# A change to a kernel

A Trainium2 kernel in raw Bass for eight cores. Each change is traced through the code before it is run; then its result is given, and at the end why.

## The inputs

From the reference program:

~~~python
kernel_name = 'mk_early_fusion_d2_tok_img768_r4_0912c6'
~~~

The reference program's inputs, by name, type and shape, before any split over the cores:

~~~text
x: float32 [32, 3, 64, 64]
txt: float32 [32, 77, 192]
L0_tok_W: float32 [192, 768]
L0_tok_b: float32 [192]
L0_attn_qkv_weight: float32 [576, 192]
L0_attn_qkv_bias: float32 [576]
L0_attn_proj_weight: float32 [192, 192]
L0_attn_proj_bias: float32 [192]
L0_ffn_gate_w: float32 [8, 192]
L0_ffn_shared_gate: float32 [2, 768, 192]
L0_ffn_shared_up: float32 [2, 768, 192]
L0_ffn_shared_down: float32 [2, 192, 768]
L0_ffn_routed_gate: float32 [8, 768, 192]
L0_ffn_routed_up: float32 [8, 768, 192]
L0_ffn_routed_down: float32 [8, 192, 768]
L1_attn_W_in: float32 [192, 1548]
L1_attn_conv_w: float32 [4, 1548]
L1_attn_theta_raw: float32 [1, 1, 12, 64, 1]
L1_attn_w_int_raw: float32 [1, 1, 6, 2, 64, 1]
L1_attn_decay_slopes: float32 [12]
L1_attn_score_scale: float32 [12]
L1_attn_score_bias: float32 [12]
L1_attn_phase_scale: float32 [12]
L1_attn_gated_norm_weight: float32 [1536]
L1_attn_W_readout: float32 [12, 128, 384]
L1_attn_W_gate: float32 [192, 1536]
L1_attn_W_out: float32 [2304, 192]
L1_ffn_ln1_g: float32 [192]
L1_ffn_ln1_b: float32 [192]
L1_ffn_qkv_w: float32 [576, 192]
L1_ffn_proj_w: float32 [192, 192]
L1_ffn_proj_b: float32 [192]
L1_ffn_ln2_g: float32 [192]
L1_ffn_ln2_b: float32 [192]
L1_ffn_gate_w: float32 [8, 192]
L1_ffn_gate_b: float32 [8]
L1_ffn_w1: float32 [8, 768, 192]
L1_ffn_b1: float32 [8, 768]
L1_ffn_w2: float32 [8, 192, 768]
L1_ffn_b2: float32 [8, 192]
~~~

## The kernel

This version passes the check below. Parts that the changes do not touch are left out, as marked.

~~~python
from contextlib import ExitStack, contextmanager
import numpy as np
import concourse.bass as bass
from concourse import mybir
F32 = mybir.dt.float32
BF16 = mybir.dt.bfloat16
I32 = mybir.dt.int32
ALU = mybir.AluOpType
ACT = mybir.ActivationFunctionType
X = mybir.AxisListType.X
NCORES = 8
BALL, NP_, NTXT, D = 32, 16, 77, 192
B = BALL // NCORES
L = NP_ + NTXT
T = B * L
TP = 124
TPG = 3
SPG = 4
GT = TP * TPG
G = T // GT
NTILE = T // TP
D1 = D - 128
KP = 768
HEADS, HD = 12, 16
HID, NE = 768, 8
IC = HID // 128
assert GT == SPG * L and G * GT == T and G == 1
class Core:
    def __init__(self, nc, ctx):
# ... lines 30 to 33 left out
        self.x0 = self.sb(ctx, "x0", [128, T])
        self.x1 = self.sb(ctx, "x1", [128, T])
# ... lines 36 to 42 left out
        self.kbd = self.sb(ctx, "kbd", [128, HEADS // 4, SPG, 4, L])
        self.vo = self.sb(ctx, "vo", [L, SPG, HEADS, HD + 1])
        self.PS = ctx.enter_context(nc.psum_tensor("PS", [128, 8, 512], F32))
    def sb(self, ctx, name, shape, dt=F32):
        return ctx.enter_context(self.nc.sbuf_tensor(name, shape, dt))
    def keep_busy(self, pe, count, bank=7):
        unit = self.ident[:, :].bitcast(BF16)
        for _ in range(count):
            pe.matmul(self.PS[:, bank, 0:256], unit[:, 0:128], unit[:, :], start=True, stop=True)
# ... lines 52 to 75 left out
def embed(k, a, loads, mw, aw):
    nc = k.nc
    KC = KP // 128
    with k.phase() as ctx:
# ... lines 80 to 114 left out
        n_text = len([1 for q in range(B) for _ in rows_of(q * L + NP_, NTXT)])
# ... lines 116 to 121 left out
        with nc.Block() as block:
            @block.sync
            def _(sp):
                txt = a["txt"].rearrange("b l d -> (b l) d").rearrange("(p t) d -> p t d", t=NTT)
                def text(g):
                    at = slice(edges[g], edges[g + 1])
# ... lines 128 to 136 left out
                for q in range(B):
                    for row, p, t, n in rows_of(q * L + NP_, NTXT):
# ... lines 139 to 143 left out
                for q in range(B):
                    for row, p, t, n in rows_of(q * L, NP_):
# ... lines 146 to 148 left out
            def _(po):
                po.memset(k.kbd[:, :, :, :, :], 0.0)
                for u in range(SPG):
                    po.memset(k.vo[:, u, :, HD:HD + 1], 1.0)
            @block.vector
            def _(v):
# ... lines 155 to 157 left out
                v.memset(k.x1[D1:128, :], 0.0).then_inc(consts, 1)
                v.wait_ge(consts, 4)
                v.memset(k.x1[D1:D1 + 1, :], 1.0)
# ... lines 161 to 181 left out
                def largest(g):
# ... lines 183 to 186 left out
                    while hi - lo > 1:
                        h = (hi - lo) // 2
                        top = size_of(g, slice(hi - h, hi))
                        ins = v.tensor_tensor(top, top, size_of(g, slice(lo, lo + h)), ALU.max)
# ... lines 191 to 197 left out
                def largest_weight(c, n):
                    v.wait_ge(weight_in[c], 16)
                    v.tensor_reduce(k.wmax[0:n, c:c + 1], (aw.w0, aw.w1)[c][0:n, :], X, ALU.max, apply_absolute_value=True)
# ... lines 201 to 227 left out
            def _(pe):
# ... lines 229 to 242 left out
                turn(0, tok[0:TTP, NTT - 1, :], TTP, slice(0, TTP))
# ... lines 244 to 248 left out
                turn(1, mag[:, NPT - 1, :], 128, slice(TTP, TTP + 128)).then_inc(turned, 1)
                k.keep_busy(pe, 14, 0)
            @block.scalar
            def _(act):
# ... lines 253 to 258 left out
                def sizes(g):
                    lo, hi, p = groups[g]
                    act.wait_ge(rs_ready[g], 1)
                    for x in range(lo, hi):
                        at = x - lo if g == IMAGE else x
                        act.activation(size_of(g, slice(at, at + 1))[:, 0, :], tok[0:p, x, :], ACT.Abs,
                                       scale=rs[0:p, x:x + 1], bias=nb[0:p, x:x + 1]).then_inc(normed[g], 1)
# ... lines 266 to 270 left out
                for m in range(NPT):
                    act.wait_ge(mm, m + 1)
                    act.activation(tok[:, NTT + m, :], k.PS[:, m, 0:D], ACT.Copy).then_inc(ev, 1)
# ... lines 274 to 277 left out
                act.activation(k.x0[:, :], k.PS[:, 6, 0:GT], ACT.Copy)
                act.activation(k.x1[0:D1, :], k.PS[0:D1, 7, 0:GT], ACT.Copy)
                act.preload_act_table_set("natural_log_exp_and_others")
class Spread:
# ... lines 282 to 284 left out
    def sums(self, v, src, t):
        return v.bn_stats(self.st[:, t * 6:(t + 1) * 6], src[:, t * D:(t + 1) * D])
# ... lines 287 to 297 left out
class Norm:
    def __init__(self, k, ctx, tag, src, xt, keep=None, gain=None, spread=None, column=None, again=False):
        self.k, self.src, self.xt, self.keep, self.gain = k, src, xt, keep, gain
# ... lines 301 to 322 left out
    def vector(self, v, wait=None):
        mv, src = self.mv, self.src
        if not self.known:
            for t in range(NTILE):
                if wait is not None:
                    v.wait_ge(wait, t + 1)
                self.spread.sums(v, src, t).then_inc(self.stats, 1)
# ... lines 330 to 335 left out
        for t in range(NTILE):
            dst = self.xt[:, t, :] if self.keep is None else self.keep[:, t * D:(t + 1) * D]
            v.tensor_scalar(dst, src[:, t * D:(t + 1) * D], mv[:, t * 2:t * 2 + 1],
# ... lines 339 to 348 left out
    def root(self, act):
# ... lines 350 to 352 left out
        if self.again:
            act.activation(self.sd[:, :], var, ACT.Sqrt, scale=1.0 + 1e-5, bias=self.k.eps10[0:TP, :]).then_inc(self.sd_ready, 1)
            return
        act.activation(self.sd[:, :], var, ACT.Sqrt, bias=self.k.eps5[0:TP, :]).then_inc(self.sd_ready, 1)
    def rows_a(self, act):
# ... lines 358 to 361 left out
        if self.gain:
            act.activation(k.x0[:, :], k.PS[:, 0, 0:GT], ACT.Identity, scale=gb[:, 0:1], bias=gb[:, 1:2]).then_inc(self.x0_ready, 1)
        else:
            act.activation(k.x0[:, :], k.PS[:, 0, 0:GT], ACT.Copy).then_inc(self.x0_ready, 1)
    def rows_b(self, v):
# ... lines 367 to 370 left out
        if self.gain:
            v.tensor_scalar(k.x1[0:D1, :], k.PS[0:D1, 1, 0:GT], gb[0:D1, 2:3], gb[0:D1, 3:4], ALU.mult, ALU.add).then_inc(self.x1_ready, 1)
        else:
            v.tensor_copy(k.x1[0:D1, :], k.PS[0:D1, 1, 0:GT]).then_inc(self.x1_ready, 1)
# ... lines 375 to 377 left out
class AttentionWeights:
    def __init__(self, k, ctx, tag, w, proj, home=None):
        cols = w.shape[1]
        if home is None:
            home = [k.sb(ctx, tag + n, [128, cols + D]) for n in ("wp0", "wp1")]
        self.w0, self.p0 = home[0][:, 0:cols], home[0][:, cols:cols + D]
        self.w1, self.p1 = home[1][:, 0:cols], home[1][:, cols:cols + D]
        self.loads = [(self.w0[:, :], w[0:128, :]), (self.w1[:, :], w[128:256, :]), (self.p0[:, :], proj[0:128, :]),
                      (self.p1[:, :], proj[128:256, :])]
        self.w_in = nc_sem(k, tag + "w_in")
    def load(self, sp):
        for dst, src in self.loads:
            sp.dma_start(dst, src).then_inc(self.w_in, 16)
def attention(k, tag, resid, aw, spread, smooth=False, sync_work=None, pool_work=None, twice=None, twice_column=None):
# ... lines 392 to 406 stand in the diff
        rz = k.sb(ctx, tag + "rz", [L, 2, HEADS])
        o = k.sb(ctx, tag + "o", [L, 2, HEADS, HD])
        oT0 = k.sb(ctx, tag + "oT0", [128, GT])
        oT1 = k.sb(ctx, tag + "oT1", [128, GT])
        sm = k.sb(ctx, tag + "sm", [128, 16])
        outer = inner = None
        if twice:
            rows = qT[0:TP, 0:2, :].rearrange("p a n -> p (a n)")[:, 0:NTILE * D].rearrange("p (t d) -> p t d", d=D)
# ... lines 415 to 430 stand in the diff
            return k.PS[0:L, OB[u // 2], (u % 2) * D:(u % 2 + 1) * D]
        def result_of(u):
            return k.PS[0:L, OB[u % 2], 0:HEADS * VA]
        with nc.Block() as block:
            @block.sync
            def _(sp):
                if inner:
                    inner.load(sp)
                if sync_work:
# ... lines 440 to 445 stand in the diff
                po.wait_ge(s["ones_set"], 1)
                if pool_work:
                    if smooth:
                        po.wait_ge(s["smoothed"], 4)
                    pool_work(po)
            @block.vector
            def _(v):
                if inner:
                    inner.vector(v)
# ... lines 455 to 457 left out
                if smooth:
# ... lines 459 to 469 left out
                    for c, n in enumerate((128, D1)):
                        v.tensor_scalar(sm[0:n, 12 + c:13 + c].bitcast(I32), sm[0:n, 10 + c:11 + c].bitcast(I32),
                                        -8388608, None, ALU.bitwise_and).then_inc(s["smooth_cs"], 1)
                    v.wait_ge(s["smooth_cs"], 4)
                    for c, n in enumerate((128, D1)):
                        v.reciprocal(sm[0:n, 14 + c:15 + c], sm[0:n, 12 + c:13 + c]).then_inc(s["smooth_inv"], 1)
                    v.wait_ge(s["smooth_inv"], 2)
                    for part in (slice(0, EARLY), slice(EARLY, WC)):
                        for c, (ww, n) in enumerate(((w0, 128), (w1, D1))):
# ... lines 479 to 489 stand in the diff
                    v.wait_ge(s["s_mm"], n + 1)
                    v.tensor_reduce(mx[:, h, :], scores_of(n), X, ALU.max).then_inc(s["mx_ready"], 1)
                    v.wait_ge(s["mx_ready"], n + 1)
                    after(v, "p_turned", n - RING + 1)
                    v.tensor_tensor(P[:, h, :, :], scores_of(n), mx[:, h, :].unsqueeze(2).to_broadcast([L, 4, L]),
                                    ALU.subtract).then_inc(s["s_free"], 1)
                def keep_v(u):
                    v.wait_ge(s["v_mm"], 2 * (u // 2 + 1))
                    v.tensor_copy(vo[:, u, :, 0:HD], values_of(u).rearrange("p (h d) -> p h d", d=HD)).then_inc(s["v_ev"], 1)
                def normalise(u):
                    h = u % 2
                    v.wait_ge(s["o_mm"], NC * (u + 1))
                    oo = result_of(u).rearrange("p (h d) -> p h d", d=VA)
                    v.reciprocal(rz[:, h, :], oo[:, :, HD]).then_inc(s["rz_ready"], 1)
                    v.wait_ge(s["rz_ready"], u + 1)
# ... lines 505 to 512 stand in the diff
                    shift(n)
                    if n >= 5 and n % NC == 2:
                        normalise(n // NC - 1)
                normalise(SPG - 1)
                if outer:
                    v.wait_ge(outer.xt_ready, NTILE)
                for j in range(TPG):
                    v.wait_ge(s["y_mm"], j + 1)
                    r = resid[:, j * D:(j + 1) * D]
                    v.tensor_tensor(r, k.PS[0:TP, SB[j], 0:D], r, ALU.add).then_inc(s["y_added"], 1)
# ... lines 523 to 527 left out
            def _(act):
# ... lines 529 to 532 left out
                if smooth:
                    for c, n in enumerate((128, D1)):
                        for q, src in ((0, k.gmax), (2, k.wmax)):
                            act.activation(sm[0:n, 4 + q + c:5 + q + c], src[0:n, c:c + 1], ACT.Ln).then_inc(s["smooth_ln"], 1)
                    act.wait_ge(s["smooth_sum"], 4)
                    for c, n in enumerate((128, D1)):
                        act.activation(sm[0:n, 10 + c:11 + c], sm[0:n, 8 + c:9 + c], ACT.Exp).then_inc(s["smooth_exp"], 1)
                    act.wait_ge(s["smooth_inv"], 2)
                    for c, (xx, n) in enumerate(((k.x0, 128), (k.x1, D1))):
                        act.activation(xx[0:n, :], xx[0:n, :], ACT.Copy, scale=sm[0:n, 14 + c:15 + c]).then_inc(s["x_smoothed"], 1)
# ... lines 543 to 557 stand in the diff
                    p = P[:, n % RING, :, :]
                    act.activation(p, p, ACT.Exp, scale=float(HD) ** -0.5).then_inc(s["p_ready"], 1)
                def turned_p(n):
                    act.wait_ge(s["p_turned"], n + 1)
                    after(act, "o_mm", n - RING + 1)
                    act.activation(PT[:, n % RING, :, :], k.PS[0:L, TB[n % 2], 0:4 * L].rearrange("p (j l) -> p j l", j=4),
                                   ACT.Copy).then_inc(s["pt_ready"], 1)
                def turned_out(u):
# ... lines 566 to 574 stand in the diff
                        turned_p(n - 1)
                    if n >= 7 and n % NC == 1:
                        turned_out(n // NC - 2)
                turned_p(NU - 1)
                turned_out(SPG - 2)
                turned_out(SPG - 1)
                act.preload_act_table(ACT.Sqrt)
            @block.tensor
            def _(pe):
                if inner:
                    k.keep_busy(pe, 10)
                    inner.tensor(pe)
                else:
                    k.keep_busy(pe, 26)
                ready(pe)
# ... lines 590 to 600 stand in the diff
                    pe.matmul(values_of(u), k.x1[:, t], w1[:, WQK:WC], start=False, stop=True).then_inc(s["v_mm"], 1)
# ... lines 602 to 619 stand in the diff
                def weigh(n):
                    u, c = divmod(n, NC)
                    pe.wait_ge(s["v_ev"], SPG)
                    pe.wait_ge(s["pt_ready"], n + 1)
                    after(pe, "o_ready", u - 1)
                    for j in range(4):
                        hd = 4 * c + j
                        ins = pe.matmul(result_of(u)[:, hd * VA:(hd + 1) * VA], PT[:, n % RING, j, :], vo[:, u, hd, :],
                                        start=True, stop=True)
                    ins.then_inc(s["o_mm"], 1)
                def turn_o(u):
                    pe.wait_ge(s["o_ready"], u + 1)
                    after(pe, "ot_ready", u)
# ... lines 633 to 643 stand in the diff
                    scores(n)
                for n in range(NU):
                    if n + 3 < NU:
                        scores(n + 3)
                    turn(n)
                    if n >= 1:
                        weigh(n - 1)
                    if n >= 6 and n % NC == 0:
                        turn_o(n // NC - 2)
                def project(j):
                    pe.wait_ge(s["ot_ready"], ((j + 1) * TP - 1) // L + 1)
                    t = slice(j * TP, (j + 1) * TP)
                    y = k.PS[0:TP, SB[j], 0:D]
# ... lines 657 to 660 left out
                turn_o(SPG - 2)
                pe.wait_ge(s["ones_set"], 1)
                project(0)
                turn_o(SPG - 1)
                project(1)
                project(2)
                k.keep_busy(pe, 10, TB[0])
SLOTS = 3
class ExpertBuffers:
    def __init__(self, k, ctx, tag, up, down, n_up, gate, gate_b=None):
        self.up, self.down, self.n_up = up, down, n_up
        self.xh = k.sb(ctx, tag + "xh", [128, T], BF16)
        self.xl = k.sb(ctx, tag + "xl", [128, T], BF16)
        self.xr = k.sb(ctx, tag + "xr", [128, T], BF16)
# ... lines 675 to 694 left out
    def load(self, sp, e):
        h = e % SLOTS
        for dst, src in ((self.f0[:, h, :], self.up[e, 0:128, :]),
# ... lines 698 to 701 left out
            sp.dma_start(dst, src).then_inc(self.w_in[h], 16)
    def high(self, full, h, cols):
        return full[:, h, cols].bitcast(BF16)[:, 1::2]
    def low(self, po, e):
        h = e % SLOTS
        every = slice(0, self.n_up)
# ... lines 708 to 710 left out
        po.tensor_tensor(self.dl[:, h, :], self.fd[:, h, :], self.high(self.fd, h, slice(0, IC * D)), ALU.subtract).then_inc(self.down_low, 1)
def nc_sem(k, name):
    return k.nc.alloc_semaphore(name)
class Router:
    def __init__(self, k, ctx, tag, cw, on_softmax, eb, norm, b2=None, n_cols=NE):
# ... lines 716 to 744 left out
    def logits(self, pe):
        k, eb = self.k, self.eb
        pe.wait_ge(eb.gate_in, 16 * eb.n_gate)
        for t in range(NTILE):
            y = k.PS[0:TP, self.BANK, t * NE:(t + 1) * NE]
            c = slice(t * TP, (t + 1) * TP)
            pe.matmul(y, k.x0[:, c], eb.g0[:, :], start=True, stop=False)
            ins = pe.matmul(y, k.x1[0:D1, c], eb.g1[:, :], start=False, stop=True)
# ... lines 753 to 764 left out
    def scalar(self, act):
        k, eb = self.k, self.eb
        act.activation(eb.xh[:, :], k.x0[:, :], ACT.Copy).then_inc(self.x_high, 1)
        act.wait_ge(self.norm.x1_ready, 1)
        act.activation(eb.xr[0:D1, :], k.x1[0:D1, :], ACT.Copy).then_inc(self.x_high, 1)
        act.wait_ge(self.l_mm, 1)
        act.activation(self.lg[:, :, :], k.PS[0:TP, self.BANK, 0:NTILE * NE].rearrange("p (t e) -> p t e", e=NE),
                       ACT.Copy).then_inc(self.l_ready, 1)
        act.wait_ge(self.shifted, 1)
        act.activation(self.pr[:, :, :], self.pr[:, :, :], ACT.Exp).then_inc(self.exp_ready, 1)
    def turned_weights(self, act):
        act.wait_ge(self.cw_turned, 1)
        act.activation(self.cwT[:, :], self.k.PS[0:NTILE * NE, self.BANK, 0:TP], ACT.Copy).then_inc(self.cwT_ready, 1)
# ... lines 778 to 781 left out
    def shift(self, v):
# ... lines 783 to 793 left out
        v.tensor_tensor(eb.xr[D1:2 * D1, :], k.x1[0:D1, :], eb.xr[0:D1, :], ALU.subtract).then_inc(self.x_low, 1)
# ... lines 795 to 806 left out
    def best(self, v, n):
        cand, oh = self.cand, (self.oh1, self.oh2)[n]
        src = self.pr if self.on_softmax else self.lg
        if n == 1:
            self.after(v, v.scalar_tensor_tensor(self.key[:, :, :], self.oh1[:, :, :], -1e30, src[:, :, :], ALU.mult, ALU.add))
            src = self.key
        self.after(v, v.tensor_reduce(self.r1[:, 3, :], src[:, :, :], X, ALU.max))
        self.after(v, v.tensor_tensor(cand[:, :, :], src[:, :, :], self.over(3), ALU.is_equal))
# ... lines 815 to 832 left out
def experts(k, tag, cw, n_exp, eb, gated, on_softmax, src, spread, out=None, gain=None, add_in=False, b1=None, b2=None, sync_more=None,
# ... lines 834 to 838 left out
    NCW = cw.shape[1] // NTILE
# ... lines 840 to 847 left out
    with k.phase(last=out is not None) as ctx:
# ... lines 849 to 853 left out
        norm = Norm(k, ctx, tag + "n_", src, sg[0:TP, :, :].rearrange("p a n -> p (a n)")[:, 0:NTILE * D].rearrange("p (t d) -> p t d", d=D),
# ... lines 855 to 870 left out
        with nc.Block() as block:
# ... lines 872 to 888 left out
            def _(po):
                if add_in:
                    po.tensor_tensor(k.H[:, :], k.H[:, :], src[:, :], ALU.add).then_inc(added, 1)
# ... lines 892 to 896 left out
            def _(pe):
                def first(e, c):
# ... lines 899 to 910 left out
                    for q in range(NQ):
                        w = slice(q * HID + c * 128, q * HID + (c + 1) * 128)
# ... lines 913 to 920 left out
                def second(e, c):
# ... lines 922 to 926 left out
                    w = slice(c * D, (c + 1) * D)
                    dh = eb.high(fd, h, w)
                    for j in range(TPG):
# ... lines 930 to 932 left out
                        t = slice(j * TP, (j + 1) * TP)
# ... lines 934 to 958 left out
            def _(act):
# ... lines 960 to 967 left out
                for e in range(n_exp):
                    for c in range(IC):
# ... lines 970 to 981 left out
                        act.activation(hi[:, c % NB, :], up_bank(n), ACT.Copy).then_inc(hi_ready, 1)
# ... lines 983 to 1042 left out
NWI = NZ - 1 + SPG
KV_AT = (1, 2, 3, 4, 5, 6)
Q_AT = ((7, 8), (9, 10), (11, 12))
assert len(KV_AT) == NKC == 6 and len(Q_AT) == NQC and NZ == 13
def heads_of(c):
    return 4 * (c // 2) + c % 2, 4 * (c // 2) + 2 + c % 2
class MixerWeights:
    def __init__(self, k, ctx, tag, a):
        sb = lambda n, shape: k.sb(ctx, tag + n, shape)
        self.wi0 = sb("wi0", [128, NWI * 128])
        self.wi1 = sb("wi1", [128, NWI * 128])
        self.wg0 = sb("wg0", [128, KH * 128])
        self.wg1 = sb("wg1", [128, KH * 128])
# ... lines 1056 to 1064 stand in the diff
        self.mean = sb("mean", [128, 1])
        self.sel_dram = a["c_sel"]
        self.small_loads = [(self.small[:, 0:NS + 3 * NKC], a["mm_small"])]
        self.readout_loads = [(self.nw[:, :], a["mm_nw"]), (self.wr[:, :, :, :], a["mm_wr"])]
        self.out_loads = [(self.wo[:, :, :], a["mm_wo"])]
        self.in_loads = [(self.wi0[:, :], a["mm_wi"][0:128, :]), (self.wi1[:, :], a["mm_wi"][128:256, :])]
        self.gate_loads = [(self.cwt[:, :, :], a["mm_cw"]),
                           (self.wg0[:, :], a["mm_wg"][0:128, :]), (self.wg1[:, :], a["mm_wg"][128:256, :])]
        self.loads = self.out_loads + self.in_loads + self.gate_loads
        self.w_in = nc_sem(k, tag + "w_in")
        self.small_in = nc_sem(k, tag + "small_in")
        self.readout_in = nc_sem(k, tag + "readout_in")
    def load_small(self, sp):
        for dst, src in self.small_loads:
            sp.dma_start(dst, src).then_inc(self.small_in, 16)
    def load_part(self, sp, part):
        for dst, src in (self.readout_loads, self.out_loads, self.in_loads, self.gate_loads)[part]:
            sp.dma_start(dst, src).then_inc(self.readout_in if part == 0 else self.w_in, 16)
    def scale(self, po):
# ... lines 1084 to 1091 left out
def mixer_setup(k, ctx, mw):
    par, hp, tw = mw.par, mw.hp, mw.tw
    s = {n: k.sem(ctx, "mm_" + n) for n in ("par_a", "par_v", "th_v", "tw_a", "par_ready", "tw_ready")}
    def scalar(act):
        act.preload_act_table_set("natural_log_exp_and_others")
        act.wait_ge(mw.small_in, 16 * len(mw.small_loads))
        act.activation(par[:, TH, :], par[:, TH, :], ACT.Exp, scale=-1.0).then_inc(s["par_a"], 1)
        act.activation(par[:, PSA, :], par[:, PSC, :], ACT.Abs).then_inc(s["par_a"], 1)
        act.activation(par[:, STH, :], par[:, PSC, :], ACT.Sign).then_inc(s["par_a"], 1)
        act.activation(hp[:, 3:4], hp[:, 2:3], ACT.Abs).then_inc(s["tw_a"], 1)
        act.activation(par[:, WINT, :], par[:, WINT, :], ACT.Exp).then_inc(s["par_a"], 1)
        act.wait_ge(s["tw_a"], 1)
        act.activation(hp[:, 4:5], hp[:, 3:4], ACT.Exp, scale=-1.0).then_inc(s["tw_a"], 1)
        act.wait_ge(s["tw_a"], 2)
        act.activation(hp[:, 5:6], hp[:, 4:5], ACT.Ln, bias=1.0).then_inc(s["par_a"], 1)
        act.wait_ge(s["tw_ready"], 1)
        act.activation(tw[:, :], tw[:, :], ACT.Exp, scale=hp[:, 7:8]).then_inc(s["tw_a"], 1)
        act.wait_ge(s["par_ready"], 2)
    def vector(v):
# ... lines 1111 to 1113 left out
        v.tensor_scalar(par[:, TH, :], par[:, TH, :], 1.0, None, ALU.add).then_inc(s["th_v"], 1)
        v.wait_ge(s["th_v"], 1)
        v.reciprocal(par[:, TH, :], par[:, TH, :]).then_inc(s["th_v"], 1)
        v.wait_ge(s["th_v"], 2)
        v.tensor_scalar(par[:, TH, :], par[:, TH, :], 2.999, 0.001, ALU.mult, ALU.add).then_inc(s["par_v"], 1)
        v.tensor_scalar(par[:, TMP, :], par[:, WINT, :], 1e-6, None, ALU.add).then_inc(s["par_v"], 1)
        v.scalar_tensor_tensor(hp[:, 6:7], hp[:, 2:3], 0.0, hp[:, 5:6], ALU.max, ALU.add).then_inc(s["par_v"], 1)
        v.wait_ge(s["par_v"], 3)
        v.reciprocal(par[:, TMP, :], par[:, TMP, :]).then_inc(s["par_v"], 1)
        v.tensor_scalar(hp[:, 7:8], hp[:, 6:7], -1.0, None, ALU.mult).then_inc(s["tw_ready"], 1)
        v.wait_ge(s["par_v"], 4)
        v.scalar_tensor_tensor(par[:, WINT, :], par[:, WINT, :], float(HH) ** -0.5, par[:, TMP, :], ALU.mult, ALU.mult).then_inc(s["par_v"], 1)
        v.scalar_tensor_tensor(par[:, NSTH, :], par[:, TH, :], -1.0, par[:, STH, :], ALU.mult, ALU.mult).then_inc(s["par_v"], 1)
        v.tensor_scalar(par[:, CBIAS, :], par[:, TH, :], -1.0, float(np.pi / 2), ALU.mult, ALU.add).then_inc(s["par_ready"], 1)
        v.wait_ge(s["par_v"], 6)
        v.tensor_scalar(par[:, STH, :], par[:, NSTH, :], -1.0, None, ALU.mult).then_inc(s["par_ready"], 1)
        v.tensor_scalar(par[:, TMP, :], par[:, PSA, :], -1.0, None, ALU.mult)
    return scalar, vector
def memory_mixer(k, tag, mw, spread, sync_work):
# ... lines 1133 to 1135 left out
    with k.phase() as ctx:
        wi0, wi1, wg0, wg1, wr, wo, cwt = mw.wi0, mw.wi1, mw.wg0, mw.wg1, mw.wr, mw.wo, mw.cwt
        par, hp, tw, ones, mean = mw.par, mw.hp, mw.tw, mw.ones, mw.mean
        sb = lambda n, *shape: k.sb(ctx, tag + n, [128, *shape])
        sel = sb("sel", NKC, SPG, 128)
# ... lines 1141 to 1151 left out
        z0, st, sa, pw, pd, iv = (sb(n, L) for n in ("z0", "st", "sa", "pw", "pd", "iv"))
        wk = sb("wk", 2, L)
# ... lines 1154 to 1157 left out
        gt = k.kbd[:, :, :, :, :].rearrange("p c s j l -> p (c s j l)").rearrange("p (c i n) -> p c i n", c=NKC, i=2)
# ... lines 1159 to 1172 left out
        EARLY = 4
        WB, RT, RO, SS, RB, OB = 2, 3, (0, 4), 7, 2, (6, 3)
        out_tile = lambda j: k.PS[0:TP, OB[j // 2], (j % 2) * D:(j % 2 + 1) * D]
        conv_out = lambda m: k.PS[:, CB[PLACE[m]], 0:(L if m == 0 else GT)]
# ... lines 1177 to 1191 left out
        with nc.Block() as block:
# ... lines 1193 to 1198 left out
            def _(pe):
# ... lines 1200 to 1202 left out
                def conv(m):
# ... lines 1204 to 1206 left out
                    if m == 0:
                        for q in range(SPG):
                            wc, t = slice(q * 128, (q + 1) * 128), slice(q * L, (q + 1) * L)
                            pe.matmul(conv_out(0), wi0[:, wc], k.x0[:, t], start=(q == 0), stop=False)
                            ins = pe.matmul(conv_out(0), wi1[:, wc], k.x1[:, t], start=False, stop=(q == SPG - 1))
                        ins.then_inc(s["z_mm"], 1)
                        return
                    wc = slice((m + SPG - 1) * 128, (m + SPG) * 128)
                    pe.matmul(conv_out(m), wi0[:, wc], k.x0[:, :], start=True, stop=False)
                    pe.matmul(conv_out(m), wi1[:, wc], k.x1[:, :], start=False, stop=True).then_inc(s["z_mm"], 1)
                def gate(g):
                    after(pe, "g_ready", GBPREV[g] + 1)
                    after(pe, "z_taken", GBTAKEN[g])
                    wc = slice(g * 128, (g + 1) * 128)
                    y = k.PS[:, GB[g], 0:GT]
                    pe.matmul(y, wg0[:, wc], k.x0[:, :], start=True, stop=False)
                    pe.matmul(y, wg1[:, wc], k.x1[:, :], start=False, stop=True).then_inc(s["g_mm"], 1)
                def spread(c, what):
# ... lines 1225 to 1231 left out
                    for q in range(SPG):
                        ins = pe.matmul(k.PS[:, (WB, RT)[what], q * L:(q + 1) * L], sel[:, c, q, :], wk[:, what, :], start=True, stop=True)
# ... lines 1234 to 1246 left out
                def readout(c, q):
# ... lines 1248 to 1254 left out
                    if q == 2:
                        for half in range(2):
                            at = slice(half * EX + 128, half * EX + EX)
                            for part in range(2):
                                for i in range(2):
                                    rows = slice(64 * i, 64 * i + 64)
                                    ins = pe.matmul(k.PS[rows, RO[n % 2] + half, 0:GT], wr[rows, c, part, at],
                                                    f[rows, c % 3, part, :], start=(part == 0), stop=(part == 1))
                                    if half == 1 and part == 1:
                                        ins.then_inc(s["ro_mm"], 1)
                        return
                    for part in range(2):
                        for i in range(2):
                            rows = slice(64 * i, 64 * i + 64)
                            ins = pe.matmul(k.PS[:, RO[n % 2] + i, 0:GT], wr[rows, c, part, q * EX:q * EX + 128],
                                            f[rows, c % 3, part, :], start=(part == 0), stop=(part == 1))
                            if part == 1:
                                ins.then_inc(s["ro_mm"], 1)
                def spread_scale():
                    pe.wait_ge(s["rs_ready"], 1)
                    for j in range(NTILE):
                        ins = pe.matmul(k.PS[:, RB, j * TP:(j + 1) * TP], rs[0:TP, j:j + 1].to_broadcast([TP, 128]),
                                        k.ident[0:TP, 0:TP], start=True, stop=True)
                    ins.then_inc(s["rsb_mm"], 1)
                def out_product(n, j):
# ... lines 1280 to 1283 left out
                    t = slice(j * TP, (j + 1) * TP)
# ... lines 1285 to 1339 left out
            def _(act):
# ... lines 1341 to 1344 left out
                def tap(m):
                    act.wait_ge(s["z_mm"], PLACE[m] + 1)
                    act.activation(zdst(m), conv_out(m), ACT.Copy, scale=cwt[:, m, KS - 1:KS]).then_inc(s["tap_a"], 1)
# ... lines 1348 to 1353 left out
                def softplus_start():
                    act.wait_ge(s["z0_ready"], 1)
                    act.activation(st[:, :], z0[:, :], ACT.Identity, scale=hp[:, 0:1], bias=hp[:, 1:2]).then_inc(s["sp_a"], 1)
                    act.wait_ge(s["sp_a"], 1)
                    act.activation(sa[:, :], st[:, :], ACT.Abs).then_inc(s["sp_a"], 1)
                def softplus_end():
                    act.wait_ge(s["sp_a"], 2)
                    act.activation(sa[:, :], sa[:, :], ACT.Exp, scale=-1.0).then_inc(s["sp_a"], 1)
# ... lines 1362 to 1366 left out
                def divide(c):
                    act.wait_ge(s["d_ready"], c + 1)
                    act.activation(r[:, c, :], dd[:, c, :], ACT.Ln, scale=-1.0).then_inc(s["r_a"], 1)
                    act.wait_ge(s["r_a"], c + 1)
                    act.activation(r[:, c, :], r[:, c, :], ACT.Exp, scale=-1.0).then_inc(s["r_ready"], 1)
                def trig(c):
                    if c < EARLY:
                        act.wait_ge(s["inv_ready"], c + 1)
                    else:
                        act.wait_ge(s["late_ready"], c - EARLY + 1)
                    after(act, "prod_ready", c - 1)
                    act.activation(cs[:, c % 2, 0, :], r[:, c, :], ACT.Sin, scale=par[:, TH, c:c + 1], bias=par[:, CBIAS, c:c + 1])
                    act.activation(cs[:, c % 2, 1, :], r[:, c, :], ACT.Sin, scale=par[:, NSTH, c:c + 1],
                                   bias=par[:, STH, c:c + 1]).then_inc(s["trig_ready"], 1)
# ... lines 1381 to 1388 left out
                def keep(c, q):
                    n = 3 * c + q
                    act.wait_ge(s["ro_mm"], 2 * n + 2)
                    if q < 2:
                        act.activation((zz, yg)[q][:, c, :, :], read_out(n), ACT.Copy).then_inc(s["kept"], 1)
                        return
                    act.activation(dr[:, c, :, :], read_out(n), ACT.Copy).then_inc(s["kept"], 1)
                def tanh(c):
                    act.wait_ge(s["gs_ready"], 2 * c + 1)
                    act.activation(yg[:, c, :, :], yg[:, c, :, :], ACT.Tanh, scale=0.5).then_inc(s["th_ready"], 1)
                    act.wait_ge(s["gs_ready"], 2 * c + 2)
                    act.activation(gr[:, c, :], gr[:, c, :], ACT.Tanh, scale=0.5).then_inc(s["th_ready"], 1)
# ... lines 1401 to 1473 left out
            def _(v):
# ... lines 1475 to 1479 left out
                def taps(m):
                    n = 1 if m == 0 else SPG
# ... lines 1482 to 1485 left out
                    for q in range(1, KS):
                        ins = v.scalar_tensor_tensor(zs[:, :, q:L], ps[:, :, 0:L - q], cwt[:, m, KS - 1 - q:KS - q], zs[:, :, q:L],
# ... lines 1488 to 1492 left out
                def weights():
# ... lines 1494 to 1496 left out
                    v.tensor_tensor(st[:, :], st[:, :], tw[:, :], ALU.mult).then_inc(s["sp_v"], 1)
# ... lines 1498 to 1508 left out
                    v.tensor_tensor(wk[:, 1, 1:L], pd[:, 0:L - 1], iv[:, 1:L], ALU.mult).then_inc(s["wk_ready"], 1)
                def weighted(c):
# ... lines 1511 to 1513 left out
                    v.scalar_tensor_tensor(zw[:, 0, :], zz[:, c, 0, :], par[:, WINT, c:c + 1], k.PS[:, WB, 0:GT],
                                           ALU.mult, ALU.mult).then_inc(s["zw_ready"], 1)
                def refine(c):
                    at = c - EARLY
# ... lines 1518 to 1550 left out
                def scaled_gate(c):
# ... lines 1552 to 1554 left out
                    rb = k.PS[:, RB, 0:GT].unsqueeze(1).to_broadcast([128, 2, GT])
                    v.tensor_tensor(yg[:, c, :, :], yg[:, c, :, :], rb, ALU.mult).then_inc(s["gs_ready"], 1)
                def scaled_rest(c):
                    v.wait_ge(s["kept"], 3 * c + 3)
                    v.tensor_tensor(gr[:, c, :], gr[:, c, :], k.PS[:, RB, 0:GT], ALU.mult).then_inc(s["gs_ready"], 1)
# ... lines 1560 to 1575 left out
                for c in range(NKC):
# ... lines 1577 to 1583 left out
                    if EARLY + c < NKC:
                        refine(EARLY + c)
# ... lines 1586 to 1606 left out
            def _(po):
                def divisor(c):
                    po.wait_ge(s["az_ready"], c + 1)
                    po.tensor_scalar(dd[:, c, :], dd[:, c, :], par[:, TMP, c:c + 1], -1.0, ALU.mult, ALU.add).then_inc(s["d_ready"], 1)
# ... lines 1611 to 1628 left out
                for c in range(EARLY):
# ... lines 1630 to 1633 left out
                po.memset(k.kbd[:, :, :, :, :], 0.0)
def program(nc, a, out):
    with ExitStack() as ctx:
# ... lines 1637 to 1639 left out
        with ExitStack() as part:
            eb = ExpertBuffers(k, part, "ex1_", a["ex1_up"], a["ex1_down"], 2 * HID, a["rt1_gate"])
            cw = k.sb(part, "cw1", [TP, NTILE * (NE + 2)])
            aw = AttentionWeights(k, part, "at1_", a["at1_w"], a["at1_proj"])
            def first_loads(sp):
                for dst, src in aw.loads[2:]:
                    sp.dma_start(dst, src).then_inc(aw.w_in, 16)
# ... lines 1647 to 1654 left out
            attention(k, "at1_", k.H, aw, spread, smooth=True, sync_work=expert_loads, pool_work=first_low)
            experts(k, "ex1_", cw, NE + 2, eb, True, True, k.H, spread, sync_more=mw.load_part, pool_more=mw.scale)
# ... lines 1657 to 1668 left out
            def second_loads(sp):
                eb.load_gate(sp)
                for e in range(SLOTS):
                    eb.load(sp, e)
            def second_low(po):
                for e in range(SLOTS):
                    eb.low(po, e)
            attention(k, "at2_", k.Zr, aw, spread, sync_work=second_loads, pool_work=second_low, twice=(a["ln1_g"], a["ln1_b"]), twice_column=inner_column)
            experts(k, "ex2_", cw, NE, eb, False, False, k.Zr, spread,
                    out=out.rearrange("b l d -> (b l) d").rearrange("(t p) d -> p t d", p=TP), gain=(a["ln2_g"], a["ln2_b"]), column=last_column, add_in=True, b1=a["ex2_b1"], b2=a["ex2_b2"])
# ... lines 1679 to 1690 stand in the diff
        if last is not None:
            rows[D] = last
        return rows
    a = {}
    a["patches"] = x["x"].reshape(BALL, 3, 4, 16, 4, 16).transpose(3, 5, 1, 0, 2, 4).reshape(KP, BALL * NP_)
    a["tokWT"] = x["L0_tok_W"].T
    a["tok_b"] = x["L0_tok_b"].reshape(1, D)
# ... lines 1698 to 1704 stand in the diff
    up = np.concatenate([x["L0_ffn_routed_up"], x["L0_ffn_shared_up"]])
    down = np.concatenate([x["L0_ffn_routed_down"], x["L0_ffn_shared_down"]])
    a["ex1_up"] = np.concatenate([gate, up], axis=1).transpose(0, 2, 1)
    a["ex1_down"] = down.transpose(0, 2, 1)
    pair = np.array([[heads_of(c)[i] * HH + f for i in range(2) for f in range(HH)] for c in range(NKC)])
    nk = KH * HH
    qcol = nk + KH + 2 * np.arange(KQ * HH).reshape(NQC, 128)
    def chunks(w):
        z = np.zeros(w.shape[:-1] + (NZ, 128), w.dtype)
        z[..., 0, 0:KH] = w[..., nk:nk + KH]
# ... lines 1715 to 1718 left out
    w = chunks(x["L1_attn_W_in"])
    each = np.zeros((D, SPG, SPG, 32), w.dtype)
    for q in range(SPG):
        each[:, q, q, 0:KH] = w[:, 0, 0:KH]
    a["mm_wi"] = full(np.concatenate([each.reshape(D, SPG * 128), w[:, 1:].reshape(D, (NZ - 1) * 128)], axis=1))
    w = chunks(x["L1_attn_conv_w"])
    w[:, 0] = np.tile(w[:, 0, 0:32], (1, SPG))
    a["mm_cw"] = w.transpose(2, 1, 0)
    ph = np.repeat(x["L1_attn_phase_scale"], HH)
    par = np.stack([x["L1_attn_theta_raw"].reshape(-1)[pair], x["L1_attn_w_int_raw"].reshape(-1)[pair],
# ... lines 1729 to 1736 stand in the diff
    a["mm_wg"] = full(x["L1_attn_W_gate"][:, by_part])
    w = x["L1_attn_W_readout"].reshape(KH * 2 * HH, 2 * EX)
    a["mm_wr"] = w[by_part].reshape(NKC, 2, 128, 2 * EX).transpose(2, 0, 1, 3)
    w = x["L1_attn_W_out"].reshape(KH, EX, D)
    by_chunk = w[[list(heads_of(c)) for c in range(NKC)]]
    rest = by_chunk[:, :, 128:].reshape(NKC, 1, 128, D)
    a["mm_wo"] = np.concatenate([by_chunk[:, :, :128], rest], axis=1).reshape(3 * NKC, 128, D).transpose(1, 0, 2)
    a["c_sel"] = np.zeros((128, NKC, SPG, 128), np.float32)
    for c in range(NKC):
        for i, h in enumerate(heads_of(c)):
            for q in range(SPG):
# ... lines 1748 to 1750 left out
    a["at2_w"] = full(qkv(x["L1_ffn_qkv_w"]))
    a["at2_proj"] = full(x["L1_ffn_proj_w"].T, x["L1_ffn_proj_b"])
    a["rt2_gate"], a["rt2_gate_b"] = x["L1_ffn_gate_w"].T, x["L1_ffn_gate_b"].reshape(1, NE)
    a["ex2_up"] = x["L1_ffn_w1"].transpose(0, 2, 1)
    a["ex2_b1"] = x["L1_ffn_b1"].reshape(NE * IC, 128).T
    a["ex2_down"] = x["L1_ffn_w2"].transpose(0, 2, 1)
    half = NTILE
    a["ex2_b2"] = np.zeros((half, NE, half, D), np.float32)
    for t in range(half):
        a["ex2_b2"][t, :, t] = x["L1_ffn_b2"]
    a["ex2_b2"] = a["ex2_b2"].reshape(half * NE, half, D)
    return {n: np.ascontiguousarray(v) for n, v in a.items()}
def build(nc, arrays):
    a = {n: nc.dram_tensor(n + "_dram", v.shape, F32, kind="ExternalInput").ap() for n, v in arrays.items()}
    out = nc.dram_tensor("out_dram", (B, L, D), F32, kind="ExternalOutput").ap()
    program(nc, a, out)
def kernel(**inputs):
    import concourse.bacc as bacc
    from concourse.bass_utils import run_bass_kernel_spmd
    shared = layout({n: np.asarray(v) for n, v in inputs.items()})
    patches, tok_w = shared.pop("patches"), shared.pop("tokWT").reshape(KP // 128, 128, D)
    per_core = []
    for core in range(NCORES):
        order = np.roll(np.arange(BALL), -core * B)
        mine = dict(shared)
        own = patches.reshape(KP, BALL, NP_)[:, order].reshape(KP // 128, 128, BALL * NP_)
        mine["emb"] = np.ascontiguousarray(np.concatenate([own, tok_w], axis=2).transpose(1, 0, 2))
        mine["txt"] = np.ascontiguousarray(shared["txt"][order])
# ... lines 1779 to 1782 left out
    return np.concatenate([r.results[core]["out_dram"] for core in range(NCORES)], axis=0)
~~~

## The check

Each version is built for the chip and then run in the instruction-level simulator with its race detector on. The run must end, and the outputs must be finite and agree with the reference within bounds. A version can fail by a data race, a semaphore race, a deadlock, NaN or inf, wrong values, a read of memory that it has not written, or a refusal by the build. The simulator fills memory that was never written with NaN and refuses most reads of bytes that still belong to an earlier tile.

## Change 1, to the kernel above

~~~diff
--- before.py
+++ after.py
@@ -392,15 +392,17 @@
     nc = k.nc
     NC = HEADS // 4
     NU = SPG * NC
-    WQK = 2 * NC * 128
+    WQK = 3 * 128
     WC = WQK + D
-    EARLY = (NC + 1) * 128
+    EARLY = 2 * 128
+    HALF = 64
+    ROWS = (slice(0, HALF), slice(HALF, 128), slice(0, HALF))
     VA = HD + 1
     RING = 4
     with k.phase() as ctx:
         w0, w1, p0, p1 = aw.w0, aw.w1, aw.p0, aw.p1
         kbd, vo = k.kbd, k.vo
-        qT = k.sb(ctx, tag + "qT", [128, NC, GT])
+        qT = k.sb(ctx, tag + "qT", [128, 3, GT])
         P = k.sb(ctx, tag + "P", [L, RING, 4, L])
         PT = k.sb(ctx, tag + "PT", [L, RING, 4, L])
         mx = k.sb(ctx, tag + "mx", [L, RING, 4])
@@ -415,16 +417,22 @@
             outer = Norm(k, ctx, tag + "no_", k.H, None, keep=resid, spread=spread)
             inner = Norm(k, ctx, tag + "ni_", k.H, rows, gain=twice, spread=spread, column=twice_column, again=True)
         names = ("smooth_ln", "smooth_sum", "smooth_exp", "smooth_cs", "smooth_inv", "smoothed", "x_smoothed",
-                 "q_mm", "k_mm", "q_ev", "k_ev_a", "k_ev_v", "v_mm", "v_ev", "s_mm", "mx_ready",
+                 "q_mm", "k_mm", "r_mm", "q_ev", "k_ev_a", "k_ev_v", "v_mm", "v_ev", "s_mm", "q_rest", "mx_ready",
                  "s_free", "p_ready", "p_turned", "pt_ready", "o_mm", "rz_ready", "o_ready", "o_turned", "ot_ready",
                  "y_mm", "y_added", "stats", "rows_set", "ones_set")
         s = {n: k.sem(ctx, tag + n) for n in names}
-        SB, KB, TB, TO, OB = (0, 1, 2), (3, 4, 5), (4, 5), 3, (6, 7)
+        SB, KB, RB, TB, TO, OB = (0, 1, 2), 3, 5, (4, 5), 3, (6, 7)
         def after(e, sem, count):
             if count > 0:
                 e.wait_ge(s[sem], count)
         def ready(e):
             e.wait_ge(aw.w_in, 16 * (2 if smooth else 4))
+        def keys_of(c):
+            rows, bank = (ROWS[c], KB) if c < 2 else (slice(HALF, 128), RB)
+            return k.PS[rows, bank, 0:GT].rearrange("p (s l) -> p s l", s=SPG)
+        def share_of(c, j):
+            rows = ROWS[c] if c < 2 else slice(HALF, 128)
+            return k.mask[rows, j:j + 1]
         def scores_of(n):
             return k.PS[0:L, SB[n % len(SB)], 0:4 * L].rearrange("p (j l) -> p j l", j=4)
         def values_of(u):
@@ -440,6 +448,7 @@
                     sync_work(sp)
             @block.gpsimd
             def _(po):
+                po.memset(qT[HALF:128, 2, :], 0.0).then_inc(s["q_rest"], 1)
                 po.memset(oT1[D1:128, :], 0.0).then_inc(s["rows_set"], 1)
                 po.wait_ge(s["rows_set"], 1)
                 po.memset(oT1[D1:D1 + 1, :], 1.0).then_inc(s["ones_set"], 1)
@@ -479,11 +488,9 @@
                             v.tensor_scalar(ww[0:n, part], ww[0:n, part], sm[0:n, 12 + c:13 + c], None, ALU.mult).then_inc(s["smoothed"], 1)
                 ready(v)
                 def keep_k(c):
-                    v.wait_ge(s["k_mm"], c + 1)
-                    for j in (2, 3):
-                        r = slice(32 * j, 32 * j + 32)
-                        src = k.PS[r, KB[c], 0:GT].rearrange("p (s l) -> p s l", s=SPG)
-                        ins = v.tensor_copy(kbd[r, c, :, j, :], src)
+                    v.wait_ge(s["k_mm" if c < 2 else "r_mm"], 1)
+                    for j in range(4):
+                        ins = v.tensor_scalar(kbd[ROWS[c], c, :, j, :], keys_of(c), share_of(c, j), None, ALU.mult)
                     ins.then_inc(s["k_ev_v"], 1)
                 def shift(n):
                     h = n % RING
@@ -505,8 +512,8 @@
                     after(v, "o_turned", u - 1)
                     v.tensor_tensor(o[:, h, :, :], oo[:, :, 0:HD], rz[:, h, :].unsqueeze(2).to_broadcast([L, HEADS, HD]),
                                     ALU.mult).then_inc(s["o_ready"], 1)
-                for c in range(NC):
-                    keep_k(c)
+                keep_k(1)
+                keep_k(2)
                 for u in range(SPG):
                     keep_v(u)
                 for n in range(NU):
@@ -543,15 +550,16 @@
                 ready(act)
                 if not smooth:
                     act.preload_act_table(ACT.Exp)
-                def keep_q(c):
-                    act.wait_ge(s["q_mm"], c + 1)
-                    act.activation(qT[:, c, :], k.PS[:, SB[c], 0:GT], ACT.Copy).then_inc(s["q_ev"], 1)
-                def keep_k(c):
-                    act.wait_ge(s["k_mm"], c + 1)
-                    for j in (0, 1):
-                        r = slice(32 * j, 32 * j + 32)
-                        src = k.PS[r, KB[c], 0:GT].rearrange("p (s l) -> p s l", s=SPG)
-                        ins = act.activation(kbd[r, c, :, j, :], src, ACT.Copy)
+                def keep_q():
+                    act.wait_ge(s["q_mm"], 1)
+                    act.activation(qT[:, 0, :], k.PS[:, SB[0], 0:GT], ACT.Copy).then_inc(s["q_ev"], 1)
+                def keep_last_q():
+                    act.wait_ge(s["r_mm"], 1)
+                    act.activation(qT[0:HALF, 2, :], k.PS[0:HALF, RB, 0:GT], ACT.Copy).then_inc(s["q_ev"], 1)
+                def keep_k():
+                    act.wait_ge(s["k_mm"], 1)
+                    for j in range(4):
+                        ins = act.activation(kbd[ROWS[0], 0, :, j, :], keys_of(0), ACT.Copy, scale=share_of(0, j))
                     ins.then_inc(s["k_ev_a"], 1)
                 def exps(n):
                     act.wait_ge(s["s_free"], n + 1)
@@ -566,9 +574,9 @@
                     act.wait_ge(s["o_turned"], u + 1)
                     act.activation(oT0[:, u * L:(u + 1) * L], k.PS[:, TO, 0:L], ACT.Copy)
                     act.activation(oT1[0:D1, u * L:(u + 1) * L], k.PS[0:D1, TO, L:2 * L], ACT.Copy).then_inc(s["ot_ready"], 1)
-                for c in range(NC):
-                    keep_q(c)
-                    keep_k(c)
+                keep_q()
+                keep_k()
+                keep_last_q()
                 for n in range(NU):
                     exps(n)
                     if n >= 1:
@@ -590,11 +598,11 @@
                 if smooth:
                     pe.wait_ge(s["smoothed"], 2)
                     pe.wait_ge(s["x_smoothed"], 2)
-                def q_or_k(half, c):
-                    wc = slice((half * NC + c) * 128, (half * NC + c + 1) * 128)
-                    y = k.PS[:, (SB, KB)[half][c], 0:GT]
+                def block_of(b):
+                    wc = slice(b * 128, (b + 1) * 128)
+                    y = k.PS[:, (SB[0], KB, RB)[b], 0:GT]
                     pe.matmul(y, w0[:, wc], k.x0[:, :], start=True, stop=False)
-                    pe.matmul(y, w1[:, wc], k.x1[:, :], start=False, stop=True).then_inc(s[("q_mm", "k_mm")[half]], 1)
+                    pe.matmul(y, w1[:, wc], k.x1[:, :], start=False, stop=True).then_inc(s[("q_mm", "k_mm", "r_mm")[b]], 1)
                 def values(u):
                     t = slice(u * L, (u + 1) * L)
                     pe.matmul(values_of(u), k.x0[:, t], w0[:, WQK:WC], start=True, stop=False)
@@ -602,18 +610,19 @@
                 def scores(n):
                     u, c = divmod(n, NC)
                     if u == 0:
-                        pe.wait_ge(s["q_ev"], min(n + 1, NC))
-                        pe.wait_ge(s["k_ev_a"], c + 1)
-                        pe.wait_ge(s["k_ev_v"], c + 1)
+                        pe.wait_ge(s["q_ev"], c // 2 + 1)
+                        if c == 0:
+                            pe.wait_ge(s["k_ev_a"], 1)
+                        else:
+                            pe.wait_ge(s["k_ev_v"], c)
+                        if c == 2:
+                            pe.wait_ge(s["q_rest"], 1)
                     after(pe, "s_free", n - len(SB) + 1)
-                    pe.matmul(k.PS[0:L, SB[n % len(SB)], 0:4 * L], qT[:, c, u * L:(u + 1) * L], kbd[:, c, u, :, :],
+                    pe.matmul(k.PS[0:L, SB[n % len(SB)], 0:4 * L], qT[:, c // 2 * 2, u * L:(u + 1) * L], kbd[:, c, u, :, :],
                               start=True, stop=True).then_inc(s["s_mm"], 1)
                 def turn(n):
                     after(pe, "pt_ready", n - 1)
                     pe.wait_ge(s["p_ready"], n + 1)
-                    if n < 2:
-                        pe.wait_ge(s["k_ev_a"], n + 2)
-                        pe.wait_ge(s["k_ev_v"], n + 2)
                     for j in range(4):
                         ins = pe.transpose(k.PS[0:L, TB[n % 2], j * L:(j + 1) * L], P[:, n % RING, j, :], k.ident[0:L, 0:L])
                     ins.then_inc(s["p_turned"], 1)
@@ -633,11 +642,11 @@
                     oc = o[:, u % 2, :, :].rearrange("p h d -> p (h d)")
                     pe.transpose(k.PS[:, TO, 0:L], oc[:, 0:128], k.ident[0:L, 0:L])
                     pe.transpose(k.PS[0:D1, TO, L:2 * L], oc[:, 128:D], k.ident[0:L, 0:L]).then_inc(s["o_turned"], 1)
-                for c in range(NC):
-                    q_or_k(0, c)
-                    if smooth and c == 1:
-                        pe.wait_ge(s["smoothed"], 4)
-                    q_or_k(1, c)
+                block_of(0)
+                block_of(1)
+                if smooth:
+                    pe.wait_ge(s["smoothed"], 4)
+                block_of(2)
                 for u in range(SPG):
                     values(u)
                 for n in range(NC):
@@ -1056,9 +1065,9 @@
         self.wr = sb("wr", [128, NKC, 2, 2 * EX])
         self.wo = sb("wo", [128, 3 * NKC, D])
         self.cwt = sb("cwt", [128, NZ, KS])
-        NS = 8 + L
+        NS = 12 + L
         self.small = sb("small", [128, NS + 8 * NKC])
-        self.hp, self.tw = self.small[:, 0:8], self.small[:, 8:NS]
+        self.hp, self.tw, k.mask = self.small[:, 0:8], self.small[:, 12:NS], self.small[:, 8:12]
         self.par = self.small[:, NS:NS + 8 * NKC].rearrange("p (i c) -> p i c", c=NKC)
         self.nw = sb("nw", [128, KH])
         self.ones = sb("ones", [128, L])
@@ -1679,12 +1688,8 @@
 def layout(x):
     def col(v, n=1):
         return v.reshape(-1, n)
-    def heads32(w):
-        p = np.zeros((HEADS, 32) + w.shape[1:], w.dtype)
-        p[:, 0:HD] = w.reshape((HEADS, HD) + w.shape[1:])
-        return p.reshape((HEADS * 32,) + w.shape[1:])
     def qkv(w):
-        return np.concatenate([heads32(w[0:D]), heads32(w[D:2 * D]), w[2 * D:3 * D]], axis=0).T
+        return np.concatenate([w[0:128], w[D:D + 128], w[128:D], w[D + 128:2 * D], w[2 * D:3 * D]], axis=0).T
     def full(w, last=None):
         rows = np.zeros((256,) + w.shape[1:], w.dtype)
         rows[0:D] = w
@@ -1698,7 +1703,7 @@
     a["txt"] = x["txt"]
     a["c_ident"] = np.eye(128, dtype=np.float32)
     b = x["L0_attn_qkv_bias"]
-    a["at1_w"] = full(qkv(x["L0_attn_qkv_weight"]), np.concatenate([heads32(b[0:D]), heads32(b[D:2 * D]), b[2 * D:]]))
+    a["at1_w"] = full(qkv(x["L0_attn_qkv_weight"]), qkv(b))
     a["at1_proj"] = full(x["L0_attn_proj_weight"].T, x["L0_attn_proj_bias"])
     a["rt1_gate"] = x["L0_ffn_gate_w"].T
     gate = np.concatenate([x["L0_ffn_routed_gate"], x["L0_ffn_shared_gate"]])
@@ -1729,8 +1734,9 @@
                             ph[pair]]).transpose(2, 0, 1).reshape(128, 3 * NKC)
     each = np.zeros((32, 8), np.float32)
     each[0:KH, 0:3] = np.stack([x["L1_attn_score_scale"], x["L1_attn_score_bias"], x["L1_attn_decay_slopes"]], axis=1)
+    mask = (np.arange(128)[:, None] // HD % 4 == np.arange(4)[None, :]).astype(np.float32)
     dist = np.tile((MAXLEN - 1 - np.arange(L)).astype(np.float32), (128, 1))
-    a["mm_small"] = np.concatenate([np.tile(each, (SPG, 1)), dist, par], axis=1)
+    a["mm_small"] = np.concatenate([np.tile(each, (SPG, 1)), mask, dist, par], axis=1)
     by_part = np.array([[[h * 2 * HH + part * HH + f for h in heads_of(c) for f in range(HH)] for part in range(2)]
                         for c in range(NKC)]).reshape(-1)
     a["mm_nw"] = x["L1_attn_gated_norm_weight"].reshape(-1)[by_part].reshape(KH, 128).T
~~~

### Trace

1. The hunks in order.
 - Constants: WQK 768 to 384, so WC is 576; EARLY 512 to 256; HALF and ROWS are new; `qT` keeps its shape [128, 3, 372].
 - Names: semaphores `r_mm` and `q_rest`; KB becomes bank 3, RB is bank 5; `keys_of`, `share_of` read PSUM and `k.mask`.
 - Pool: a memset of `qT[64:128, 2, :]`.
 - Vector: `keep_k` takes four masked `tensor_scalar`s, for c = 1 and 2 only.
 - Scalar: `keep_q`, `keep_k`, `keep_last_q`.
 - Tensor: three `block_of` products, new waits in `scores`, two waits removed from `turn`, a new `qT` index.
 - MixerWeights: `small` grows by 4 columns, holding `k.mask`.
 - `layout`: `heads32` goes, `qkv` is reordered, `mm_small` gets the mask.

2. Weight columns. `qkv` concatenates Q 0:128, K 0:128, Q 128:192, K 128:192, V: 128+128+64+64+192 = 576 = WC. Block 0 is Q of heads 0-7, block 1 is K of heads 0-7, and block 2 holds Q of heads 8-11 on rows 0:64 and K of heads 8-11 on rows 64:128. V starts at 384 = WQK. `qkv(b)` on a 1-D bias slices the same way and `.T` leaves it alone, so `rows[D] = last` takes 576 values. The printed uses of `heads32` are all replaced. `cols` follows `w.shape[1]`, so `p0` and `p1` follow too.

3. Does each score product contract the right rows? Chunk c must give heads 4c..4c+3.
 - c = 0: `qT` index `0 // 2 * 2` = 0; `kbd[0:64, 0]` holds K of heads 0-3; rows 64:128 must be zero to cancel Q of heads 4-7.
 - c = 1: index 0 again; `kbd[64:128, 1]` holds heads 4-7 and rows 0:64 must be zero.
 - c = 2: index 2; `kbd[0:64, 2]` comes from PSUM rows 64:128, heads 8-11, against Q in `qT[0:64, 2]`.
 The mask is `p // 16 % 4 == j`: rows 16..31 give j = 1, rows 80..95 give 5 % 4 = 1. For c = 2 `share_of` uses rows 64:128, aligned with its input, so input row 64+16j+f lands on row 16j+f. That agrees with Q's order.

4. Are the unwritten halves of `kbd` zero? Embed has `po.memset(k.kbd[:, :, :, :, :], 0.0)`. The mixer reuses `kbd` as `gt` and ends with the same full memset, so attention 2 starts clean too. Attention 1 writes only its diagonal bands plus masked zeros. In `qT`, slot 2 rows 64:128 have the new memset; without it they could be NaN times zero. `scores` with c == 2 has `pe.wait_ge(s["q_rest"], 1)`, raised by that memset. Closed.

5. Does that memset hit the inner norm's alias? `rows` is `qT[0:TP, 0:2, :]`, cut to 576 of 744 columns. Slot 2 begins at column 744. There is no overlap. `keep_q` writes slot 0 only after `q_mm`, whose matmul needs the `x0` and `x1` derived from those rows.

6. PSUM. Block 0 goes to bank 0, block 1 to bank 3, block 2 to bank 5; values to 6 and 7. Bank 3 is read by scalar on partitions 0:64 and by vector on 64:128; bank 5 likewise. The Trainium skill's PSUM page gives collision as per bank and 32-partition quadrant, with different quadrants of one bank running clean. 0:64 and 64:128 share no quadrant. Each block is one start/stop pair over all 128 rows, so every read row is written.

7. Semaphores through the first trips. `q_mm`, `k_mm` and `r_mm` each reach 1.
 - Scalar: `keep_q` raises `q_ev` to 1, `keep_k` raises `k_ev_a` to 1, `keep_last_q` raises `q_ev` to 2.
 - Vector: `keep_k(1)` waits `k_mm`, giving `k_ev_v` 1; `keep_k(2)` waits `r_mm`, giving 2.
 - scores(0): `q_ev` 1, `k_ev_a` 1; it overwrites bank 0 only after `keep_q` has read it.
 - scores(1): `q_ev` 1, `k_ev_v` 1.
 - scores(2): `q_ev` 2, `k_ev_v` 2, `q_rest` 1.
 Each increment sits on the last of four operations of one FIFO queue. `q_ev` counts two operations of the scalar queue alone. No count is met by a different increment. For n = 3 to 11 the waits are already behind PE in its program order.

8. The removed waits in `turn`: does turn(1) overwrite bank 5 before its readers finish? PE runs scores(0..2) before the loop. scores(2) has waited for `q_ev` 2 and `k_ev_v` 2, which are exactly the scalar and vector reads of bank 5. turn(0) writes bank 4, which the projections no longer use. `turn_o` writes bank 3, much later; its two readers were covered by `k_ev_a` 1 and `k_ev_v` 1. Closed.

9. Smoothing. The first part scales columns 0:256 and makes `smoothed` 2; the second makes it 4. `block_of(0)` and `block_of(1)` read only 0:256 after 2; `pe.wait_ge(s["smoothed"], 4)` stands before `block_of(2)` and the values. Vector finishes smoothing before its `keep_k`, and scalar passes `ready` first, so no cycle forms.

10. Legality. `tensor_scalar` has a PSUM input, an fp32 [64, 1] SBUF scalar and an SBUF output; input and output shapes are [64, 4, 93]. For c = 2 it moves start 64 to start 0; `v.tensor_tensor(eb.xr[D1:2 * D1, :], k.x1[0:D1, :], ...)` makes the same kind of move the other way. Scalar's `ACT.Copy` with a per-partition scale matches the ScalarE page's [128,1] pointer operand, and `keep_k` starts at 0 throughout. Pool's memset is in SBUF.

11. Who writes `k.mask`? `mm_small` is 8 + 4 + 93 + 18 columns, and the load covers `0:NS + 3 * NKC` = 123. `hp` is 0:8, the mask 8:12, `tw` 12:105, `par` from 105. The setup writes `hp` up to column 7, `tw` and `par`, never 8:12. Is the load complete before attention 1? `mixer_setup`'s scalar part waits for `small_in`, and `embed` takes `mw`, but the lines that call `load_small` and the setup are left out.

12. Is `small` still alive in attention 2? The construction of `mw` is among the left-out lines. It must precede `embed`, so before attention 1, and must last through the mixer. Nothing printed frees it or writes columns 8:12 after the load. Space: `small` gains 16 bytes per partition, and each weight pair shrinks by 1536 bytes where it is allocated at its own size.

13. Forecast. The printed lines show no fault. The riskiest access is turn(1) into bank 5 with its own waits gone, and scores(2)'s `q_ev` and `k_ev_v` waits close it. The remaining risk is the load and lifetime of `k.mask`, in left-out lines. A pass is expected.

Verdict before the run: it passes the check (chance of passing: 85 in 100).

### Result

The version passed the check. It also gave the right result on a Trainium2 chip.

## Why change 1 passed

A near version failed with a data race:

~~~text
PsumBankConflict: PSUM bank conflict (core 0): Activation READ(PS) and the earlier DVE READ(PS) both use PSUM bank 3, partitions 0-31, and nothing orders them: the earlier instruction is DVE instruction #126 and engine Activation is only synchronized with DVE instructions through #122.
[cut]
~~~

From that version to this one (the hunks that bear on the fault; 4 others are left out):

~~~diff
--- before.py
+++ after.py
@@ -489,5 +490,5 @@
                 def keep_k(c):
                     v.wait_ge(s["k_mm" if c < 2 else "r_mm"], 1)
-                    for j in (2, 3):
+                    for j in range(4):
                         ins = v.tensor_scalar(kbd[ROWS[c], c, :, j, :], keys_of(c), share_of(c, j), None, ALU.mult)
                     ins.then_inc(s["k_ev_v"], 1)
@@ -512,6 +513,6 @@
                     v.tensor_tensor(o[:, h, :, :], oo[:, :, 0:HD], rz[:, h, :].unsqueeze(2).to_broadcast([L, HEADS, HD]),
                                     ALU.mult).then_inc(s["o_ready"], 1)
-                for c in range(NC):
-                    keep_k(c)
+                keep_k(1)
+                keep_k(2)
                 for u in range(SPG):
                     keep_v(u)
@@ -550,11 +551,14 @@
                 if not smooth:
                     act.preload_act_table(ACT.Exp)
-                def keep_q(c):
-                    act.wait_ge(s["q_mm" if c == 0 else "r_mm"], 1)
-                    act.activation(qT[:, c, :], k.PS[:, SB[0] if c == 0 else RB, 0:GT], ACT.Copy).then_inc(s["q_ev"], 1)
-                def keep_k(c):
-                    act.wait_ge(s["k_mm" if c < 2 else "r_mm"], 1)
-                    for j in (0, 1):
-                        ins = act.activation(kbd[ROWS[c], c, :, j, :], keys_of(c), ACT.Copy, scale=share_of(c, j))
+                def keep_q():
+                    act.wait_ge(s["q_mm"], 1)
+                    act.activation(qT[:, 0, :], k.PS[:, SB[0], 0:GT], ACT.Copy).then_inc(s["q_ev"], 1)
+                def keep_last_q():
+                    act.wait_ge(s["r_mm"], 1)
+                    act.activation(qT[0:HALF, 2, :], k.PS[0:HALF, RB, 0:GT], ACT.Copy).then_inc(s["q_ev"], 1)
+                def keep_k():
+                    act.wait_ge(s["k_mm"], 1)
+                    for j in range(4):
+                        ins = act.activation(kbd[ROWS[0], 0, :, j, :], keys_of(0), ACT.Copy, scale=share_of(0, j))
                     ins.then_inc(s["k_ev_a"], 1)
                 def exps(n):
@@ -571,9 +575,7 @@
                     act.activation(oT0[:, u * L:(u + 1) * L], k.PS[:, TO, 0:L], ACT.Copy)
                     act.activation(oT1[0:D1, u * L:(u + 1) * L], k.PS[0:D1, TO, L:2 * L], ACT.Copy).then_inc(s["ot_ready"], 1)
-                keep_q(0)
-                keep_k(0)
-                keep_k(1)
-                keep_q(1)
-                keep_k(2)
+                keep_q()
+                keep_k()
+                keep_last_q()
                 for n in range(NU):
                     exps(n)
~~~

The easiest place to break is bank 3, which holds K for heads 0-7, because two engines drain it. Here Activation reads it through `keys_of(0)`, rows 0:64, in its `keep_k()`. DVE reads it through `keys_of(1)`, rows 64:128, in `keep_k(1)`. No 32-partition quadrant is shared, so the two need no order. Bank 5 is split alike: `qT[0:HALF, 2, :]` takes rows 0:64, and DVE's `keep_k(2)` takes 64:128.

The near version kept the old split by j: DVE did `for j in (2, 3)` for every chunk, Activation `for j in (0, 1)`. With the mask, each j reads all of `keys_of(c)`, so both engines read rows 0:64 of bank 3 for c = 0. Both wait only on `k_mm`. The message reports exactly that kind of overlap: Activation READ and DVE READ, bank 3, partitions 0-31. It gives no source lines, but in the printed attention code only `keep_k(0)` on DVE reads partitions 0-31 of bank 3. Activation's other read of those partitions of that bank, in `turned_out`, waits for `o_turned`, which follows DVE's `o_ready`, so the pair is the two `keep_k(0)`. In the kernel before the change, each j read only its own rows `32 * j`, so the j split was also a quadrant split.

The rule is in the message and in the Trainium skill's PSUM page, which counts a read against a read on one bank and quadrant as a collision and measures it on trn2. The near version on a chip: not run.

The trace in hindsight. The forecast was right, and step 6 decided it with the row split of banks 3 and 5.

Step 7 says "Each increment sits on the last of four operations"; that is false for `q_ev`, since `keep_q` and `keep_last_q` are one activation each. Only `k_ev_a` and `k_ev_v` follow four.

Step 12 says "each weight pair shrinks by 1536 bytes"; 960 - 576 = 384 columns is 1536 bytes for one tile, so a pair shrinks by 3072.

Steps 11 and 12 rested on left-out lines for the load and lifetime of `k.mask`; the pass and the right result on the chip settle that doubt for these runs. Step 13 ranked bank 5 after the removed waits as riskiest, while the near version broke on the bank 3 reads.

To carry over. When a copy out of PSUM changes from a row slice per index to a masked read of the whole row range, recheck which engine reads which 32-partition quadrant of each bank, because a split by index no longer separates the engines and two unordered reads already conflict.
